# A change to a kernel

A Trainium2 kernel in Tile. Each change is traced through the code before it is run; then its result is given, and at the end why.

## The kernel

This version passes the check below. Parts that the changes do not touch are left out, as marked.

~~~python
import itertools
import math
from contextlib import ExitStack, nullcontext
import numpy as np
import concourse.bass as bass
import concourse.tile as tile
from concourse import mybir
from concourse.ap import dram_disjoint_views
from concourse.masks import make_identity
# ... lines 10 to 15 stand in the diff
OP = mybir.AluOpType
PSUM = bass.MemoryType.PSUM
DRAM = bass.MemoryType.DRAM
P = 128
M0, M1 = 64, 32
V = 3 * M1
F = M0 + V
NT = 3
GB = 6
NTAB = 4
AHEAD = 3
WT = 3
WN = 32
BW = 25
WP = 2
NBIN = 256
CAP = 512
DW = 24
GN = 500
GP = 512
# ... lines 36 to 41 stand in the diff
    return n + P
@with_exitstack
def gnn_kernel(ctx: ExitStack, tc: tile.TileContext, a: dict, out: bass.AP):
    nc = tc.nc
    x = a["x"]
    N = x.shape[0]
    ET = a["src"].shape[1]
    E = ET * P
    T1W = F + M1 + 3 * M0
    oC1, oS1, oB1 = 0, M1, M1 + F
    ROWS = -(-(N + P + 1) // P) * P
    const = ctx.enter_context(tc.tile_pool(name="const", bufs=1))
    dram = ctx.enter_context(tc.tile_pool(name="dram", bufs=1, space=DRAM))
    T1 = dram.tile([ROWS, T1W], F32, name="T1")
    T0 = dram.tile([N + DW, 5 * F], F32, name="T0s")
    NG = -(-N // GN)
    hT = dram.tile([NG, F, GP], F32, name="hT")
    hX = dram.tile([NG, 3, M0, GP], BF16, name="hX")
    hV = dram.tile([NG, 3, 2 * M1, GP], BF16, name="hV")
    xs = dram.tile([N, F], F32, name="xs")
    hs = dram.tile([N, F], F32, name="hs")
    msgs = dram.tile([E + CAP, F + 1], F32, name="msgs")
    agg = [dram.tile([ROWS, F], F32, name=f"wagg{j}") for j in range(2)]
    ident = const.tile([P, P], F32, name="ident")
    make_identity(nc, ident)
    zero = const.tile([P, 400], F32, name="zero")
# ... lines 68 to 72 left out
        for lo, hi, s in scales:
# ... lines 74 to 77 left out
    def index(pool, n):
        t = pool.tile([P, ET], I32, name=n + "_i")
        nc.sync.dma_start(t, a[n])
        return t
    def edge_attr(pool):
        t = pool.tile([P, ET, 4], F32, name="attr")
        nc.sync.dma_start(t, a["attr4"])
        return t
    def iota(name, pattern, base, step, dtype=F32, pool=const):
        t = pool.tile([P] + [c for _, c in pattern], dtype, name=name)
        nc.gpsimd.iota(t, pattern=pattern, base=base, channel_multiplier=step,
                       allow_small_or_imprecise_dtypes=True)
# ... lines 90 to 96 stand in the diff
    pair_i = const.tile([P, NP], I32, name="pair_i")
    nc.scalar.dma_start(pair_i, a["pairs"].to_broadcast([P, NP]))
# ... lines 99 to 104 stand in the diff
    start_f = const.tile([P, NBIN], F32, name="start_f")
    start_i = const.tile([1, NBIN], I32, name="start_i")
    def check(cp, cpp):
        nc.sync.dma_start(src_i, a["src"])
        dst_i = index(cp, "dst")
        src_f = cp.tile([P, ET], F32, name="src_f")
        nc.vector.tensor_copy(src_f, src_i)
        q_i = cp.tile([P, ET], I32, name="q_i")
        r = cp.tile([P, ET], F32, name="r")
        r2 = cp.tile([P, ET], F32, name="r2")
# ... lines 115 to 117 left out
        nc.vector.scalar_tensor_tensor(r, qb, -float(BW), src_f, op0=OP.mult, op1=OP.add)
        nc.vector.tensor_single_scalar(r2, r, 0.0, op=OP.is_lt)
        nc.vector.tensor_sub(qb, qb, r2)
        nc.vector.tensor_single_scalar(r2, r, float(BW), op=OP.is_ge)
        nc.vector.tensor_add(qb, qb, r2)
        nc.vector.tensor_copy(q_i, qb)
        EP = -(-ET // 8) * 8
# ... lines 125 to 128 left out
        for j, (op, v) in enumerate(((OP.arith_shift_right, 4), (OP.bitwise_and, 15))):
            nc.vector.tensor_single_scalar(dig, q_i, v, op=op)
            nc.vector.tensor_copy(digb[:, :ET], dig)
            o = cp.tile([P, EP // 8, 16, 8], BF16, name="dig0") if j == 0 else \
                cp.tile([P, 16, EP // 8, 8], BF16, name="dig1")
# ... lines 134 to 164 left out
        base_f = cp.tile([P, NW], F32, name="base_f")
        nc.vector.tensor_copy(base_f, base_i)
        pair_f = cp.tile([P, NP], F32, name="pair_f")
# ... lines 168 to 176 left out
        nc.vector.tensor_tensor(rel[:, :full].rearrange("p (w t) -> p w t", t=WT),
                                dst_f[:, :full].rearrange("p (w t) -> p w t", t=WT),
                                base_f[:, :ET // WT, None].to_broadcast([P, ET // WT, WT]), op=OP.subtract)
        if full < ET:
            nc.vector.tensor_scalar_sub(rel[:, full:], dst_f[:, full:], base_f[:, NW - 1:NW])
        nc.vector.tensor_tensor(r.rearrange("p (w t) -> p w t", t=WP), dst_f.rearrange("p (w t) -> p w t", t=WP),
                                pair_f[:, :, None].to_broadcast([P, NP, WP]), op=OP.subtract)
        bad = cp.tile([P, ET], F32, name="bad")
        nc.vector.tensor_single_scalar(bad, rel, 0.0, op=OP.is_lt)
        for v, lim, op in ((rel, WN - 1, OP.is_gt), (r, DW - 1, OP.is_gt), (r, 0, OP.is_lt)):
            nc.vector.scalar_tensor_tensor(bad, v, float(lim), bad, op0=op, op1=OP.add)
        nc.vector.scalar_tensor_tensor(bad, dst_f, float(N), bad, op0=OP.is_lt, op1=OP.mult)
        near = cp.tile([P, NW], F32, name="near")
# ... lines 190 to 228 stand in the diff
        for b, (c, rows) in enumerate(bl):
            nc.tensor.transpose(p[:w, c:c + rows], h[:rows, b, lo:hi], ident[:rows, :rows])
        t = pool.tile([w, 4 * P], F32, name=name)
        n = sum(bl[-1])
        nc.scalar.copy(t[:, :n], p[:w, :n])
# ... lines 234 to 243 stand in the diff
            if hi > lo and rows:
                d = rows_of(tab, r0 + lo * P, (hi - lo) * rows, rows)
                if store:
                    eng.dma_start(d, t[:rows, lo:hi])
                else:
                    eng.dma_start(t[:rows, lo:hi], d)
# ... lines 250 to 256 stand in the diff
            hi = min(lo + P, ROWS)
# ... lines 258 to 343 stand in the diff
            row = iota("row", [[0, 1]], 0, 1, pool=wp)
            upto = wp.tile([P, P], BF16, name="upto")
            every = wp.tile([P, P], F16, name="every")
            less = wp.tile([P, P], F32, name="less")
            nc.vector.tensor_scalar(less, lane, row, None, op0=OP.is_gt)
            nc.vector.scalar_tensor_tensor(upto, ident, float(OWN), less, op0=OP.mult, op1=OP.add)
            nc.gpsimd.memset(every, 1.0)
            off = wp.tile([P, 1], F32, name="off")
            nc.gpsimd.memset(off, -float(OWN))
            lo_i = wp.tile([P, NBIN], I32, name="lo_i")
            hi_i = wp.tile([P, NBIN], I32, name="hi_i")
# ... lines 355 to 357 left out
            lo_f = wp.tile([P, NBIN], F32, name="lo_f")
            hi_f = wp.tile([P, NBIN], F32, name="hi_f")
            nc.vector.tensor_copy(lo_f, lo_i)
            nc.vector.tensor_copy(hi_f, hi_i)
            seen = deep.tile([P, NBIN], F16, name="seen")
            nc.vector.scalar_tensor_tensor(seen, lo_f, row, hi_f, op0=OP.is_gt, op1=OP.add)
            views = dram_disjoint_views(msgs, NV)
            G = 2 * WP
# ... lines 366 to 376 stand in the diff
                                  .to_broadcast([DW, 5, nb]))
                wide[b] = dstb, attb
            def load(i):
                t0, nt = steps[i]
                if t0 % CB == 0:
# ... lines 382 to 390 stand in the diff
                made[i] = [tws]
            def sides(i):
                t0, nt = steps[i]
                dstb, attb = wide[t0 // CB]
                ds, hots = [], []
                for w in range(t0 // WP, (t0 + nt) // WP):
                    o = (w * WP % CB) * P
                    d = pool.tile([5 * DW, WP, P], F32, name="d", bufs=6)
                    nc.vector.scalar_tensor_tensor(d.rearrange("p t e -> p (t e)"), dstb[:, o:o + WP * P],
                                                   pairl[:5 * DW, w:w + 1], attb[:, o:o + WP * P],
                                                   op0=OP.is_equal, op1=OP.mult)
                    ds.append(d)
                for t in range(t0, t0 + nt):
                    hot = deep.tile([P, NBIN], BF16, name="hot")
                    nc.vector.tensor_scalar(hot, binb, qb[:, t:t + 1], None, op0=OP.is_equal)
                    before = state["seen"]
                    state["seen"] = deep.tile([P, NBIN], F16, name="seen")
                    nc.vector.tensor_tensor(state["seen"], before, hot, op=OP.add)
                    hots.append((before, hot))
                made[i] += [ds, hots]
# ... lines 411 to 435 stand in the diff
                for j in range(nt):
                    nc.gpsimd.indirect_dma_start(
                        out=views[(t0 + j) % NV][:, :], out_offset=bass.IndirectOffsetOnAxis(ap=pos_i[:, j:j + 1], axis=0),
                        in_=rec[:, j], in_offset=None)
            with tc.manual_schedule(engines={mybir.EngineType.PE, mybir.EngineType.DVE, mybir.EngineType.Activation}):
                n = len(steps)
                for i in range(3):
                    load(i)
                for i in range(n + 2):
                    if i + 3 < n:
                        load(i + 3)
                    if i < n:
                        sides(i)
                    if 0 <= i - 1 < n:
# ... lines 450 to 455 stand in the diff
            pool = s.enter_context(tc.tile_pool(name="u", bufs=1))
            two = s.enter_context(tc.tile_pool(name="u2", bufs=2))
            recs = s.enter_context(tc.tile_pool(name="ur", bufs=3))
            wide = s.enter_context(tc.tile_pool(name="ux", bufs=2))
            prod = s.enter_context(tc.tile_pool(name="prod", bufs=4))
            pair = s.enter_context(tc.tile_pool(name="pair", bufs=5))
            pprod = s.enter_context(tc.tile_pool(name="pprod", bufs=2))
            py = s.enter_context(tc.tile_pool(name="py", bufs=2, space=PSUM))
            pu = s.enter_context(tc.tile_pool(name="pu", bufs=1, space=PSUM))
            pt = s.enter_context(tc.tile_pool(name="pt", bufs=2, space=PSUM))
            f0, f1 = 1.0 / math.sqrt(5120.0), 1.0 / 64.0
            def scaled(name, scale):
                t = weight(wp, name)
# ... lines 469 to 495 left out
            mv = wp.tile([P, 4, 2], F32, name="umv")
            nc.gpsimd.memset(mv, 0.0)
            eps = wp.tile([P, 1], F32, name="eps")
            nc.gpsimd.memset(eps, EPS)
            last = []
            quads = [(g, q) for g, (_, n) in enumerate(groups) for q in range(0, n // BW, 4)]
            got = {}
            def fetch(k):
# ... lines 504 to 508 left out
                for b in range(nq):
                    with tc.issue_after(last[-1]) if last else nullcontext():
                        at = nc.sync.value_load(start_i[0:1, b0 + b:b0 + b + 1], min_val=0, max_val=E)
                    last.append(nc.sync.dma_start(got[g, q][:, b], msgs[bass.ds(at, CAP), :]
                                                  .rearrange("(p i) f -> p i f", i=4)).ins)
            def sums(g, a):
                r0, n = groups[g]
                qs = [(q, min(4, n // BW - q)) for q in range(0, n // BW, 4)]
                hots, ags = [], []
                def ones(q, nq):
                    rl = two.tile([P, 4, 4], F32, name="rl")
                    nc.scalar.activation(rl[:, :nq], got[g, q][:, :nq, :, F], AF.Copy, scale=-1.0,
                                         bias=float(r0 + q * BW))
# ... lines 522 to 542 left out
                    p = pt.tile([P, 4 * P], F32, name="ptr")
# ... lines 544 to 565 left out
                        p = pt.tile([P, 4 * P], F32, name="ptr")
# ... lines 567 to 592 left out
            class Group:
# ... lines 594 to 613 left out
                    xb = self.early[c] = wide.tile([P, 2, 4 * P], F32, name="xb")
# ... lines 615 to 633 left out
                            pr = prod.tile([P, 3, 4 * P], F32, name="pr")
# ... lines 635 to 669 left out
                def back(self):
                    r0, n = self.r0, self.n
                    bl = blocks_of(n)
                    nb, most = len(bl), bl[0][1]
# ... lines 674 to 678 left out
                    xo = pool.tile([P, 4, F], F32, name="uxo")
# ... lines 680 to 682 left out
                    ps = {}
# ... lines 684 to 686 left out
                            p = ps[b] = pt.tile([P, 4 * P], F32, name="ptr")
# ... lines 688 to 694 left out
                    st = pool.tile([P, 4, 6], F32, name="st")
# ... lines 696 to 700 left out
                    sd = pool.tile([P, 4], F32, name="sd")
# ... lines 702 to 704 left out
                    rs = pool.tile([P, 4], F32, name="rs")
                    nc.vector.reciprocal(rs[:most, :nb], sd[:most, :nb])
                    nm = pool.tile([P, 2, 4], F32, name="unm")
                    for b in range(nb):
                        nc.scalar.activation(nm[:most, 0, b:b + 1], mv[:most, b, 0:1], AF.Copy,
                                             scale=rs[:most, b:b + 1])
                    nc.scalar.mul(nm[:most, 1, :nb], nm[:most, 0, :nb], -1.0)
                    h = pool.tile([P, 4, F], F32, name="uh")
                    for b, (_, rows) in enumerate(bl):
                        nc.scalar.activation(h[:rows, b], xo[:rows, b], AF.Relu,
                                             bias=nm[:rows, 1, b:b + 1], scale=rs[:rows, b:b + 1])
# ... lines 716 to 721 left out
                        p = pt.tile([P, 4 * P], F32, name="ptr")
# ... lines 723 to 729 left out
                    for b in range(nb + 1):
                        if b < nb:
                            c, rows = bl[b]
                            p = ps[b] = pt.tile([P, 4 * P], F32, name="ptr")
                            nc.tensor.matmul(p[:rows, 0:96], ts[0][:, c:c + rows], n0, start=True, stop=True)
                            nc.tensor.matmul(p[:rows, 96:384], ts[1][:, c:c + rows], n1, start=True, stop=True)
                        if b:
                            c, rows = bl[b - 1]
                            tt = pool.tile([P, T1W], F32, name="utt", bufs=2)
                            nc.scalar.copy(tt[:rows], ps.pop(b - 1)[:rows, :T1W])
                            nc.sync.dma_start(T1[r0 + c:r0 + c + rows, :], tt[:rows])
                        yield
            eng = mybir.EngineType
            with tc.manual_schedule(engines={eng.PE, eng.DVE, eng.Activation, eng.Pool}):
                R = len(plan)
                stream = [(g, kind, c) for g in range(len(groups)) for kind, c in plan]
# ... lines 746 to 751 stand in the diff
                    if grp.done():
                        backs.append(grp.back())
                        next(backs[-1])
                for k in range(3):
                    fetch(k)
                gs = {0: Group(0)}
                for _ in gs[0].sums:
# ... lines 759 to 764 stand in the diff
                        gs[rows[0][1]].repeat(rows.pop(0)[2])
                    while early and early[0][0] <= i + 2 and early[0][1] == g:
                        gs[g].ahead(early.pop(0)[2])
                    if r == 2:
                        while queue and queue[0][2] is not gs[g]:
                            pop()
                    for item in gs[g].first(kind, c):
                        queue.append((g, i + later[kind], gs[g], item))
# ... lines 773 to 775 left out
                    while queue and queue[0][1] <= i and queue[0][2].begun:
                        pop()
                    for _ in range((2, 2, 0, 1)[r % 4] if r >= 3 and g + 1 < len(groups) else 0):
                        next(gs[g + 1].sums, end)
                    for _ in range((1, 2, 0, 1)[r % 4]):
                        while backs and next(backs[0], end) is end:
                            backs.pop(0)
                    if r == R - 1 and g + 1 < len(groups):
                        for _ in gs[g + 1].sums:
# ... lines 785 to 791 stand in the diff
    def early(pool):
        e = {"blk": {}, "attr": {}, "pool": pool}
        K = GB * 16
        rad = e["rad"] = pool.tile([K + 1, GB * F], F32, name="wrad")
        for r in (slice(0, K), slice(K, K + 1)):
            nc.scalar.dma_start(rad[r], a["rad"][r])
        def piece(k, pool):
            t0 = k * CH * GB
            nt = min(CH * GB, ET - t0)
# ... lines 801 to 812 left out
    def windows(e):
        with ExitStack() as s:
# ... lines 815 to 818 left out
            pm = s.enter_context(tc.tile_pool(name="wpm", bufs=2, space=PSUM))
            pa = s.enter_context(tc.tile_pool(name="wpa", bufs=1, space=PSUM))
# ... lines 821 to 824 left out
            state = {}
# ... lines 826 to 835 left out
            def gate(u):
# ... lines 837 to 840 left out
                ps = []
# ... lines 842 to 848 left out
            def messages(u, ps):
# ... lines 850 to 866 left out
                tb = pool.tile([P, GB, 3, M0], F32, name="wtb")
# ... lines 868 to 926 left out
    def last():
        with tc.tile_pool(name="fw", bufs=1) as wp, tc.tile_pool(name="f", bufs=3) as pool, \
                tc.tile_pool(name="fp1", bufs=2, space=PSUM) as pt, tc.tile_pool(name="fp2", bufs=2, space=PSUM) as pm:
# ... lines 930 to 950 left out
    def general():
        with ExitStack() as gs:
            const = gs.enter_context(tc.tile_pool(name="gconst", bufs=1))
            keep = gs.enter_context(tc.tile_pool(name="gkeep", bufs=1))
            parts(const, keep)
    def parts(const, keep):
# ... lines 957 to 961 left out
        NG = -(-NB // 4)
        T0 = dram.tile([ROWS, T0W], F32, name="gT0")
        T1 = dram.tile([ROWS, T1W], F32, name="gT1")
        agg = [[dram.tile([ROWS, F], F32, name=f"agg{l}_{j}") for j in range(NTAB)] for l in range(2)]
        idx_i = {k: index(const, k) for k in ("src", "dst")}
        rowno = const.tile([P, 1], F32, name="rowno")
        nc.gpsimd.iota(rowno, pattern=[[0, 1]], base=N, channel_multiplier=1,
                       allow_small_or_imprecise_dtypes=True)
# ... lines 970 to 980 left out
        def norm_relu(pool, xt, dst, nb, rows):
            mv = pool.tile([P, 4, 2], F32, name="mv")
            st = pool.tile([P, 4, 6], F32, name="st")
            for b in range(nb):
                nc.vector.bn_stats(st[:rows, b], xt[:rows, b])
                nc.vector.bn_aggr(mv[:rows, b], st[:rows, b])
            sd = pool.tile([P, 4], F32, name="sd")
            nc.vector.tensor_scalar_add(sd[:rows, :nb], mv[:rows, :nb, 1], EPS)
            nc.scalar.activation(sd[:rows, :nb], sd[:rows, :nb], AF.Sqrt)
            rs = pool.tile([P, 4], F32, name="rs")
            nc.vector.reciprocal(rs[:rows, :nb], sd[:rows, :nb])
            nm = pool.tile([P, 4], F32, name="nm")
            nc.vector.scalar_tensor_tensor(nm[:rows, :nb], mv[:rows, :nb, 0], -1.0, rs[:rows, :nb],
                                           op0=OP.mult, op1=OP.mult)
            for b in range(nb):
                nc.scalar.activation(dst[:rows, b], xt[:rows, b], AF.Relu,
                                     bias=nm[:rows, b:b + 1], scale=rs[:rows, b:b + 1])
        def transposed(pool, psum, h, nb, rows, lo, hi, name, eng):
            p = psum.tile([P, 4 * P], F32, name="ptr")
# ... lines 1000 to 1011 left out
        with tc.tile_pool(name="pwp", bufs=1) as pwp:
# ... lines 1013 to 1019 left out
        groups = []
        for g in range(NG):
            r0 = g * 4 * P
# ... lines 1023 to 1029 left out
        for tab, w in ((T0, T0W), (T1, T1W)):
            for lo in range(N, ROWS, P):
                hi = min(lo + P, ROWS)
                for c in range(0, w, 400):
                    nc.scalar.dma_start(tab[lo:hi, c:min(c + 400, w)], zero[:hi - lo, :min(400, w - c)])
        with tc.tile_pool(name="a", bufs=2) as pool, tc.tile_pool(name="ap1", bufs=2, space=PSUM) as pt, \
                tc.tile_pool(name="ap2", bufs=2, space=PSUM) as pm:
            for g, r0, n, nb, rows in groups:
                xt = pool.tile([P, 4, F], F32, name="xt", bufs=3)
                nc.sync.dma_start(xt[:rows, :nb], rows_of(x, r0, n, rows))
                h = hh[g]
                norm_relu(pool, xt, h, nb, rows)
                nc.vector.tensor_add(xh[g][:rows], xt[:rows, :nb], h[:rows])
                s = transposed(pool, pt, h, nb, rows, 0, M0, "sT", "v")
                v = transposed(pool, pt, h, nb, rows, M0, F, "vT", "s")
                tt = pool.tile([P, 4, T0W], F32, name="tt")
                for b in range(nb):
                    c = slice(b * rows, (b + 1) * rows)
                    pp = pm.tile([P, 1024], F32, name="pp")
                    for lo, lhs, w in ((0, s, m0[:, 0:64]), (64, v, m1[:, 0:96]),
                                       (160, s, m0[:, 64:128]), (224, v, m1[:, 96:192]),
                                       (512, s, m0[:, 128:160]), (544, v, m1[:, 192:384])):
                        nc.tensor.matmul(pp[:rows, lo:lo + w.shape[1]], lhs[:, c], w, start=True, stop=True)
                    nc.vector.tensor_copy(tt[:rows, b, 0:oC0], pp[:rows, 0:oC0])
# ... lines 1054 to 1060 stand in the diff
            oC, oB = (oC0, oB0) if layer == 0 else (oC1, oB1)
            frm, to = ("dst", "src") if layer == 0 else ("src", "dst")
            cs, cv = (3, 0) if layer == 0 else (0, 1)
            with ExitStack() as s:
                once = s.enter_context(tc.tile_pool(name="once", bufs=1))
                attr = edge_attr(once)
                ixf = once.tile([P, ET], F32, name="ixf")
                nc.vector.tensor_copy(ixf, idx_i[to])
                sp = once.tile([P, ET], F32, name="sp")
                nc.vector.tensor_scalar(sp, ixf, -1.0, rowno, op0=OP.mult, op1=OP.add)
# ... lines 1071 to 1107 left out
                for u, (t0, nt) in enumerate(tiles):
# ... lines 1109 to 1113 left out
                    same = pool.tile([P, NT, P], F32, name="same")
# ... lines 1115 to 1132 left out
                    tb = pool.tile([P, NT, 3, M0], F32, name="tmpb")
# ... lines 1134 to 1167 left out
        with ExitStack() as s:
            wp = s.enter_context(tc.tile_pool(name="wp", bufs=1))
            pool = s.enter_context(tc.tile_pool(name="c", bufs=1))
            two = s.enter_context(tc.tile_pool(name="c2", bufs=2))
            prod = s.enter_context(tc.tile_pool(name="prod", bufs=6))
            py = s.enter_context(tc.tile_pool(name="py", bufs=4, space=PSUM))
            pu = s.enter_context(tc.tile_pool(name="pu", bufs=1, space=PSUM))
            pt = s.enter_context(tc.tile_pool(name="pt", bufs=2, space=PSUM))
            def big(name, shape, lo, hi, src, scale):
# ... lines 1177 to 1190 left out
            pick = wp.tile([V, V, M1], F32, name="pick")
            nc.vector.tensor_copy(pick, ident[:V, :V, None].to_broadcast([V, V, M1]))
            d0 = wp.tile([P, 2, M0], F32, name="d0")
            nc.vector.tensor_copy(d0, ident[:, None, M0:P].to_broadcast([P, 2, M0]))
            d1 = wp.tile([V, 3, 4, M1], F32, name="d1")
            for k in range(3):
                nc.vector.tensor_copy(d1[:, k], ident[:V, None, M1 * k:M1 * k + M1].to_broadcast([V, 4, M1]))
            s0 = wp.tile([P, 62 + P], F32, name="s0")
            nc.gpsimd.memset(s0, 0.0)
            for i in range(2):
                nc.gpsimd.memset(s0[64 * i:64 * i + 64, 62 + i:63 + i], 1.0)
            s1 = wp.tile([P, 92 + V], F32, name="s1")
            nc.gpsimd.memset(s1, 0.0)
# ... lines 1204 to 1210 stand in the diff
                h = hh[g]
                xan = pool.tile([P, 4, P], F32, name="xan")
                a1n = pool.tile([P, 4, V], F32, name="a1n")
                nc.scalar.copy(xan[:rows, :nb, 0:M0], h[:rows, :, 0:M0])
                nc.vector.tensor_add(xan[:rows, :nb, M0:P], A[:, :, 0:M0], B[:, :, 0:M0])
                nc.vector.tensor_add(a1n[:rows, :nb], A[:, :, M0:F], B[:, :, M0:F])
                xa = transposed(two, pt, xan, nb, rows, 0, P, "xa", "s")
                x1 = transposed(two, pt, h, nb, rows, M0, F, "x1", "s")
                a1 = transposed(pool, pt, a1n, nb, rows, 0, V, "a1", "s")
                def spread(where, name, pickd, src):
                    p = pt.tile([P, 4 * P], F32, name="ptr")
# ... lines 1222 to 1229 left out
            def products(sides, between):
# ... lines 1231 to 1255 left out
                for i, (w, rhs, after) in enumerate(steps):
# ... lines 1257 to 1259 left out
                    for other, o, sw in after:
                        pr = prod.tile([P, 4 * P], F32, name="pr")
# ... lines 1262 to 1275 left out
            def back(u0, u1, g, r0, n, nb, rows):
# ... lines 1277 to 1279 left out
                    p = pt.tile([P, 4 * P], F32, name="ptr")
# ... lines 1281 to 1284 left out
                sT = transposed(pool, pt, h, nb, rows, 0, M0, "sT", "s")
                vT = transposed(pool, pt, h, nb, rows, M0, F, "vT", "s")
                tt = pool.tile([P, 4, T1W], F32, name="tt")
                for b in range(nb):
                    c = slice(b * rows, (b + 1) * rows)
                    p = pt.tile([P, 4 * P], F32, name="ptr")
# ... lines 1291 to 1295 left out
            sides, rest = front(*groups[0]), lambda: None
            for i, g in enumerate(groups):
# ... lines 1298 to 1300 left out
                rest = lambda u=u, g=g: back(*u, *g)
# ... lines 1302 to 1306 left out
        with tc.tile_pool(name="f", bufs=3) as pool, tc.tile_pool(name="fp1", bufs=2, space=PSUM) as pt, \
                tc.tile_pool(name="fp2", bufs=2, space=PSUM) as pm:
            for g, r0, n, nb, rows in groups:
                A, B = load_agg(pool, 1, r0, n, nb, rows)
# ... lines 1311 to 1313 left out
                sT = transposed(pool, pt, h, nb, rows, 0, M0, "sT", "s")
                vT = transposed(pool, pt, h, nb, rows, M0, F, "vT", "s")
                for b in range(nb):
                    c = slice(b * rows, (b + 1) * rows)
                    p = pm.tile([P, F], F32, name="pl")
                    nc.tensor.matmul(p[:rows, 0:M0], sT[:, c], ls, start=True, stop=True)
                    nc.tensor.matmul(p[:rows, M0:F], vT[:, c], lv, start=True, stop=True)
# ... lines 1321 to 1330 stand in the diff
        with tc.tile_pool(name="early", bufs=1) as pool:
            e = early(pool)
            update()
            windows(e)
        last()
    with branch.Else():
        general()
def _layout(i):
    i = {k: np.asarray(v) for k, v in i.items()}
    n, e = i["x"].shape[0], i["src"].shape[0]
    nt = -(-e // P)
    perm = np.concatenate([np.arange(M0)] + [M0 + np.arange(M1) * 3 + k for k in range(3)])
    def padded(v, rows, fill):
        r = np.full((rows,) + v.shape[1:], fill, v.dtype)
        r[:len(v)] = v
        return r
    def diagonal(*blocks):
        r = []
        for w in blocks:
            m = np.zeros((3, w.shape[0], 3, w.shape[1]), w.dtype)
            for k in range(3):
                m[k, :, k] = w
            r.append(m.reshape(3 * w.shape[0], 3 * w.shape[1]))
        return np.concatenate(r, 1)
    L0 = {k[7:]: v for k, v in i.items() if k.startswith("L0_gnn_")}
    L1 = {k[7:]: v for k, v in i.items() if k.startswith("L1_gnn_")}
    o = {"x": i["x"][:, perm]}
    for k in ("src", "dst"):
# ... lines 1359 to 1365 stand in the diff
    nq = -(-nt // GB)
    e16 = padded(i["edge_attr_16"], nt * P, 0).reshape(nt, P, 16).transpose(1, 0, 2)
    full = np.zeros((P, nq * GB, 16), e16.dtype)
    full[:, :nt] = e16
    t16 = np.ones((GB * 16 + 1, nq, P), e16.dtype)
    t16[:-1] = full.reshape(P, nq, GB * 16).transpose(2, 1, 0)
    o["attr16"] = t16
    o["m0"] = np.concatenate([L0["wm000"][:, 0], L0["lm0"], L0["wm011"][:, 0]], 1)
    o["m1"] = diagonal(L0["wm101"][:, 0], L0["lm1"], L0["wm110"][:, 0])
    o["fs0"] = np.concatenate([L0["lm0"], L0["wm000"][:, 0], L0["wm011"][:, 0]], 1)
# ... lines 1376 to 1416 left out
~~~

## The check

Each version is built for the chip and then run in the instruction-level simulator with its race detector on. The run must end, and the outputs must be finite and agree with the reference within bounds. A version can fail by a data race, a semaphore race, a deadlock, NaN or inf, wrong values, a read of memory that it has not written, or a refusal by the build. The simulator fills memory that was never written with NaN and refuses most reads of bytes that still belong to an earlier tile. Tile gives a tile its slot at its first write; tiles of one tag take their slots in the order in which the code first writes them, while other ready work may be reordered; a deadlock over slots is found when the kernel is built. The race detector takes semaphore waits and drains, with what follows from them, as order. Queue order serves between TensorE's matmuls and transposes, except in the row-tile case below; on another engine it does not order a compute instruction's write after an earlier compute instruction's read, whatever the distance. It also counts as data races, when nothing orders them, two engines on one PSUM bank and 32-partition quadrant, reads included; two matmuls from different row tiles of one tiling mode into one bank and quadrant; and two Pool instructions in which different Q7 cores both read or both write the same 16 partitions, the cores being counted from each operand's start partition. A wait on an engine's compute instruction covers its earlier compute instructions. Most reads of SBUF or PSUM bytes last written under another tensor's name are refused, padding included.

## Change 1, to the kernel above

~~~diff
--- before.py
+++ after.py
@@ -10,6 +10,7 @@
 from concourse._compat import with_exitstack
 F32 = mybir.dt.float32
 I32 = mybir.dt.int32
+I16 = mybir.dt.int16
 BF16 = mybir.dt.bfloat16
 F16 = mybir.dt.float16
 AF = mybir.ActivationFunctionType
@@ -36,6 +37,7 @@
 OWN = 1 << 17
 NV = 16
 CH = 2
+SLACK = 96
 CW = 4
 EPS = 1e-5
 def pad_row(n):
@@ -90,7 +92,7 @@
         return t
     NW, NP = -(-ET // WT), -(-ET // WP)
     NB = N // BW
-    assert E + CAP < OWN
+    assert E + CAP < OWN and N + 2 * P < 1 << 15
     assert NB * BW == N and NB <= NBIN and ET % WP == 0 and GN % (4 * BW) == 0
     base_i = const.tile([P, NW], I32, name="base_i")
     nc.scalar.dma_start(base_i, a["heads"].to_broadcast([P, NW]))
@@ -99,6 +101,10 @@
     rel = const.tile([P, ET], F32, name="rel")
     lane = iota("lane", [[1, P]], 0, 0)
     fits_i = const.tile([1, 1], I32, name="fits_i")
+    def even(tiles):
+        return -(-N * tiles // ET)
+    def bounds(w, tiles):
+        return max(0, min(N - 1, even(tiles) * w - SLACK)), min(N - 1, even(tiles) * w + SLACK)
     src_i = const.tile([P, ET], I32, name="src_i")
     qb = const.tile([P, ET], F32, name="qb")
     pairl = const.tile([P, NP], F32, name="pairl")
@@ -190,39 +196,26 @@
         nc.vector.tensor_sub(near[:, :NW - 2], base_f[:, 2:], base_f[:, :NW - 2])
         nc.vector.tensor_single_scalar(near[:, :NW - 2], near[:, :NW - 2], float(WN), op=OP.is_lt)
         nc.vector.tensor_single_scalar(zb[:, :NB], counts[:, :NB], float(CAP), op=OP.is_gt)
-        tot = cp.tile([P, 3], F32, name="tot")
+        tot = cp.tile([P, 5], F32, name="tot")
+        for j, (v, n, t) in enumerate(((base_f, NW, WT), (pair_f, NP, WP))):
+            off = iota(f"off{j}", [[even(t), n]], 0, 0, pool=cp)
+            nc.vector.tensor_sub(off, v, off)
+            o2 = cp.tile([P, n], F32, name=f"offb{j}")
+            nc.vector.tensor_single_scalar(o2, off, float(SLACK), op=OP.is_gt)
+            nc.vector.scalar_tensor_tensor(off, off, -float(SLACK), o2, op0=OP.is_lt, op1=OP.add)
+            nc.vector.tensor_reduce(tot[:, 3 + j:4 + j], off, mybir.AxisListType.X, OP.add)
         nc.vector.tensor_reduce(tot[:, 0:1], bad, mybir.AxisListType.X, OP.add)
         nc.vector.tensor_reduce(tot[:, 1:2], near[:, :NW - 2], mybir.AxisListType.X, OP.add)
         nc.vector.tensor_reduce(tot[:, 2:3], zb[:, :NB], mybir.AxisListType.X, OP.add)
         one = cp.tile([P, 1], F32, name="one")
         nc.gpsimd.memset(one, 1.0)
-        fp = cpp.tile([1, 3], F32, name="fp", tag="small")
+        fp = cpp.tile([1, 5], F32, name="fp", tag="small")
         nc.tensor.matmul(fp, one, tot, start=True, stop=True)
         fs = cp.tile([1, 1], F32, name="fs")
         nc.vector.tensor_reduce(fs, fp, mybir.AxisListType.X, OP.add)
         nc.vector.tensor_single_scalar(fits_i, fs, 0.0, op=OP.is_equal)
     def rows_of(t, r0, n, rows):
         return t[r0:r0 + n].rearrange("(b p) f -> p b f", p=rows)
-    def norm_relu(pool, xt, dst, bl):
-        nb, most = len(bl), bl[0][1]
-        mv = pool.tile([P, 4, 2], F32, name="mv")
-        st = pool.tile([P, 4, 6], F32, name="st")
-        if bl[-1][1] < most:
-            nc.gpsimd.memset(mv[:, nb - 1], 0.0)
-        for b, (_, rows) in enumerate(bl):
-            nc.vector.bn_stats(st[:rows, b], xt[:rows, b])
-            nc.vector.bn_aggr(mv[:rows, b], st[:rows, b])
-        sd = pool.tile([P, 4], F32, name="sd")
-        nc.vector.tensor_scalar_add(sd[:most, :nb], mv[:most, :nb, 1], EPS)
-        nc.scalar.activation(sd[:most, :nb], sd[:most, :nb], AF.Sqrt)
-        rs = pool.tile([P, 4], F32, name="rs")
-        nc.vector.reciprocal(rs[:most, :nb], sd[:most, :nb])
-        nm = pool.tile([P, 4], F32, name="nm")
-        nc.vector.scalar_tensor_tensor(nm[:most, :nb], mv[:most, :nb, 0], -1.0, rs[:most, :nb],
-                                       op0=OP.mult, op1=OP.mult)
-        for b, (_, rows) in enumerate(bl):
-            nc.scalar.activation(dst[:rows, b], xt[:rows, b], AF.Relu,
-                                 bias=nm[:rows, b:b + 1], scale=rs[:rows, b:b + 1])
     def transposed(pool, psum, h, bl, lo, hi, name):
         p = psum.tile([P, 4 * P], F32, name="ptr")
         w = hi - lo
@@ -234,10 +227,10 @@
         return t
     def clear(tab):
         flat = tab.rearrange("(p r) f -> p (r f)", p=P)
-        w = flat.shape[1]
-        k = next(k for k in range(1, w) if w % k == 0 and w // k <= 400)
-        nc.sync.dma_start(flat.rearrange("p (k c) -> p k c", k=k),
-                          zero[:, None, :w // k].to_broadcast([P, k, w // k]))
+        for lo in range(0, flat.shape[1], 400):
+            hi = min(lo + 400, flat.shape[1])
+            nc.scalar.dma_start(flat[:, lo:hi], zero[:, :hi - lo])
+            yield
     def transfer(eng, tab, t, r0, n, store=False):
         f = n // P
         for lo, hi, rows in ((0, f, P), (f, f + 1, n - f * P)):
@@ -250,7 +243,7 @@
     def blocks_of(n):
         return [(c, min(P, n - c)) for c in range(0, n, P)]
     groups = [(r0, min(GN, N - r0)) for r0 in range(0, N, GN)]
-    def tables(wp, pool, pt, pm):
+    def zeros():
         for lo in range(0, 5 * F, 400):
             nc.scalar.dma_start(T0[N:N + DW, lo:lo + 400], zero[:DW, :400])
         for lo in range(N, ROWS, P):
@@ -258,86 +251,110 @@
             nc.scalar.dma_start(T1[lo:hi, :], zero[:hi - lo, :T1W])
         nc.scalar.dma_start(msgs[E:E + CAP, :].rearrange("(p i) f -> p i f", p=P),
                             zero[:, None, :F + 1].to_broadcast([P, 4, F + 1]))
+    def table_weights(wp):
         s0 = weight(wp, "fs0", [(0, 64, c8), (64, 160, c96)])
         v0 = weight(wp, "fv0", [(0, 96, c32), (96, 192, c96), (192, 384, i3 * c96)])
-        stage = []
-        for i in range(3):
-            t = wp.tile([P, 22 * F + M0], F32, name=f"tt{i}")
-            nc.gpsimd.memset(t, 0.0)
-            stage.append(t)
-        starts = list(range(0, N, 4 * P))
-        xts = {}
-        def load(g):
-            xts[g] = pool.tile([P, 4, F], F32, name="xt", bufs=6)
-            transfer(nc.sync, x, xts[g], starts[g], min(4 * P, N - starts[g]))
-        for g in range(min(5, len(starts))):
-            load(g)
-        for g, r0 in enumerate(starts):
-            if g + 5 < len(starts):
-                load(g + 5)
-            n = min(4 * P, N - r0)
-            bl = blocks_of(n)
-            xt = xts.pop(g)
-            h = pool.tile([P, 4, F], F32, name="h")
-            norm_relu(pool, xt, h, bl)
-            xo = pool.tile([P, 4, F], F32, name="xo")
-            for b, (_, rows) in enumerate(bl):
-                nc.gpsimd.tensor_tensor(xo[:rows, b], xt[:rows, b], h[:rows, b], op=OP.add)
-            transfer(nc.gpsimd, xs, xo, r0, n, store=True)
-            ps = pt.tile([P, 4 * P], F32, name="ptr")
-            pv = pt.tile([P, 4 * P], F32, name="ptr")
+        eps = wp.tile([P, 1], F32, name="teps")
+        nc.gpsimd.memset(eps, EPS)
+        mv = wp.tile([P, 4, 2], F32, name="tmv")
+        nc.gpsimd.memset(mv, 0.0)
+        return s0, v0, eps, mv
+    def table_load(pool, g):
+        r0, n = groups[g]
+        xt = pool.tile([P, 4, F], F32, name="xt", bufs=3)
+        transfer(nc.sync, x, xt, r0, n)
+        return xt
+    def table(g, xt, weights, tt, pool, pa):
+        s0, v0, eps, mv = weights
+        r0, n = groups[g]
+        bl = blocks_of(n)
+        nb, most = len(bl), bl[0][1]
+        st = pool.tile([P, 4, 6], F32, name="tst")
+        for b, (_, rows) in enumerate(bl):
+            nc.vector.bn_stats(st[:rows, b], xt[:rows, b])
+        for b, (_, rows) in enumerate(bl):
+            nc.vector.bn_aggr(mv[:rows, b], st[:rows, b])
+        yield
+        sd = pool.tile([P, 4], F32, name="tsd")
+        nc.scalar.activation(sd[:most, :nb], mv[:most, :nb, 1], AF.Sqrt, bias=eps[:most])
+        yield
+        rs = pool.tile([P, 4], F32, name="trs")
+        nc.vector.reciprocal(rs[:most, :nb], sd[:most, :nb])
+        nm = pool.tile([P, 4], F32, name="tnm")
+        nc.vector.scalar_tensor_tensor(nm[:most, :nb], mv[:most, :nb, 0], -1.0, rs[:most, :nb],
+                                       op0=OP.mult, op1=OP.mult)
+        yield
+        h = pool.tile([P, 4, F], F32, name="th")
+        for b, (_, rows) in enumerate(bl):
+            nc.scalar.activation(h[:rows, b], xt[:rows, b], AF.Relu, bias=nm[:rows, b:b + 1],
+                                 scale=rs[:rows, b:b + 1])
+        yield
+        xo = pool.tile([P, 4, F], F32, name="txo")
+        for lo, hi, rows in ((0, nb - 1, P), (nb - 1, nb, bl[-1][1])):
+            nc.vector.tensor_add(xo[:rows, lo:hi], xt[:rows, lo:hi], h[:rows, lo:hi])
+        side = []
+        for lo, hi, tab in ((0, M0, hX), (M0, F, hV)):
+            w, wq = hi - lo, tab.shape[2]
+            ps = pa.tile([P, 4 * P], F32, name="tptr")
             for b, (c, rows) in enumerate(bl):
-                nc.tensor.transpose(ps[:M0, c:c + rows], h[:rows, b, 0:M0], ident[:rows, :rows])
-                nc.tensor.transpose(pv[:V, c:c + rows], h[:rows, b, M0:F], ident[:rows, :rows])
-            s = pool.tile([M0, 4 * P], F32, name="sT")
-            v = pool.tile([V, 4 * P], F32, name="vT")
-            nc.vector.tensor_copy(s[:, :n], ps[:M0, :n])
-            nc.scalar.copy(v[:, :n], pv[:V, :n])
-            parts = [pool.tile([M0, 4 * P], BF16, name=f"s{j}") for j in range(3)]
-            rest = pool.tile([M0, 4 * P], F32, name="rest")
-            nc.scalar.copy(parts[0][:, :n], ps[:M0, :n])
-            nc.gpsimd.tensor_tensor(rest[:, :n], s[:, :n], parts[0][:, :n], op=OP.subtract)
-            nc.gpsimd.tensor_copy(parts[1][:, :n], rest[:, :n])
-            nc.gpsimd.tensor_tensor(parts[2][:, :n], rest[:, :n], parts[1][:, :n], op=OP.subtract)
-            vparts = [pool.tile([2 * M1, 4 * P], BF16, name=f"v{j}") for j in range(3)]
-            vrest = pool.tile([2 * M1, 4 * P], F32, name="vrest")
-            nc.scalar.copy(vparts[0][:, :n], pv[:2 * M1, :n])
-            nc.vector.tensor_tensor(vrest[:, :n], pv[:2 * M1, :n], vparts[0][:, :n], op=OP.subtract)
-            nc.scalar.copy(vparts[1][:, :n], vrest[:, :n])
-            nc.vector.tensor_tensor(vparts[2][:, :n], vrest[:, :n], vparts[1][:, :n], op=OP.subtract)
-            cut = min(GN - r0 % GN, n)
-            for lo, hi in ((0, cut), (cut, n)):
-                if hi > lo:
-                    q, c = divmod(r0 + lo, GN)
-                    nc.scalar.dma_start(hT[q, 0:M0, c:c + hi - lo], s[:, lo:hi])
-                    nc.scalar.dma_start(hT[q, M0:F, c:c + hi - lo], v[:, lo:hi])
-                    for j in range(3):
-                        nc.gpsimd.dma_start(hX[q, j, :, c:c + hi - lo], parts[j][:, lo:hi])
-                        nc.gpsimd.dma_start(hV[q, j, :, c:c + hi - lo], vparts[j][:, lo:hi])
-            tt = stage[g % 3]
-            tb = tt[:, :20 * F].rearrange("p (b j f) -> p b j f", b=4, j=5)
-            td = tt[:, 2 * F + M0:2 * F + M0 + 20 * F].rearrange("p (b c) -> p b c", b=4)
-            for b, (c, rows) in enumerate(bl):
-                pp = pm.tile([P, 1024], F32, name="pp")
-                nc.tensor.matmul(pp[:rows, 0:160], s[:, c:c + rows], s0, start=True, stop=True)
-                nc.tensor.matmul(pp[:rows, 512:896], v[:, c:c + rows], v0, start=True, stop=True)
-                nc.vector.tensor_copy(tb[:rows, b, 0:2, 0:M0], pp[:rows, 0:128].rearrange("p (j f) -> p j f", j=2))
-                nc.scalar.copy(td[:rows, b, 0:3 * 192].rearrange("p (k c) -> p k c", k=3)[:, :, 0:M1],
-                               pp[:rows, None, 128:160].to_broadcast([rows, 3, M1]))
-                nc.vector.tensor_copy(tb[:rows, b, 2:5, 0:M0],
-                                      pp[:rows, 704:896].rearrange("p (j f) -> p j f", j=3))
-                nc.scalar.copy(tb[:rows, b, 0:2, M0:F], pp[:rows, 512:704].rearrange("p (j f) -> p j f", j=2))
-            transfer(nc.sync, T0, tt[:, :20 * F].rearrange("p (b c) -> p b c", b=4), r0, n, store=True)
-        for t in agg:
-            clear(t)
+                nc.tensor.transpose(ps[:w, c:c + rows], h[:rows, b, lo:hi], ident[:rows, :rows])
+            yield
+            if lo == 0:
+                transfer(nc.scalar, xs, xo, r0, n, store=True)
+            t = pool.tile([w, 4 * P], F32, name=f"tT{lo}")
+            parts = pool.tile([wq, 3, 4 * P], BF16, name=f"tP{lo}")
+            nc.scalar.copy(t[:, :n], ps[:w, :n])
+            nc.scalar.copy(parts[:, 0, :n], ps[:wq, :n])
+            yield
+            nc.vector.tensor_tensor(ps[:wq, :n], ps[:wq, :n], parts[:, 0, :n], op=OP.subtract)
+            yield
+            nc.scalar.copy(parts[:, 1, :n], ps[:wq, :n])
+            yield
+            nc.vector.tensor_tensor(parts[:, 2, :n], ps[:wq, :n], parts[:, 1, :n], op=OP.subtract)
+            yield
+            nc.scalar.dma_start(hT[g, lo:hi, :n], t[:, :n])
+            nc.scalar.dma_start(tab[g, :, :, :n].rearrange("i u n -> u i n"), parts[:, :, :n])
+            side.append(t)
+        s, v = side
+        tb = tt[:, :20 * F].rearrange("p (b j f) -> p b j f", b=4, j=5)
+        td = tt[:, 2 * F + M0:2 * F + M0 + 20 * F].rearrange("p (b c) -> p b c", b=4)
+        for b, (c, rows) in enumerate(bl):
+            p0 = pa.tile([P, 4 * P], F32, name="tptr")
+            nc.tensor.matmul(p0[:rows, 0:160], s[:, c:c + rows], s0, start=True, stop=True)
+            p1 = pa.tile([P, 4 * P], F32, name="tptr")
+            nc.tensor.matmul(p1[:rows, 0:384], v[:, c:c + rows], v0, start=True, stop=True)
+            yield
+            nc.vector.tensor_copy(tb[:rows, b, 0:2, 0:M0], p0[:rows, 0:128].rearrange("p (j f) -> p j f", j=2))
+            nc.scalar.copy(td[:rows, b, 0:3 * 192].rearrange("p (k c) -> p k c", k=3)[:, :, 0:M1],
+                           p0[:rows, None, 128:160].to_broadcast([rows, 3, M1]))
+            nc.vector.tensor_copy(tb[:rows, b, 2:5, 0:M0], p1[:rows, 192:384].rearrange("p (j f) -> p j f", j=3))
+            nc.scalar.copy(tb[:rows, b, 0:2, M0:F], p1[:rows, 0:192].rearrange("p (j f) -> p j f", j=2))
+            yield
+        transfer(nc.scalar, T0, tt[:, :20 * F].rearrange("p (b c) -> p b c", b=4), r0, n, store=True)
     def scatter():
         with ExitStack() as s:
             wp = s.enter_context(tc.tile_pool(name="sw", bufs=1))
+            ta = s.enter_context(tc.tile_pool(name="sa", bufs=1))
             big = s.enter_context(tc.tile_pool(name="sb", bufs=2))
             pool = s.enter_context(tc.tile_pool(name="se", bufs=3))
             deep = s.enter_context(tc.tile_pool(name="sd", bufs=16))
-            pc = s.enter_context(tc.tile_pool(name="spc", bufs=4, space=PSUM))
-            pm = s.enter_context(tc.tile_pool(name="spm", bufs=2, space=PSUM))
+            pc = s.enter_context(tc.tile_pool(name="spc", bufs=3, space=PSUM))
+            pm = s.enter_context(tc.tile_pool(name="spm", bufs=3, space=PSUM))
+            pa = s.enter_context(tc.tile_pool(name="spa", bufs=2, space=PSUM))
+            weights = table_weights(wp)
+            stage = []
+            for i in range(2):
+                t = wp.tile([P, 22 * F + M0], F32, name=f"tt{i}")
+                nc.gpsimd.memset(t, 0.0)
+                stage.append(t)
+            xts = {g: table_load(ta, g) for g in range(1, 3)}
+            def nodes():
+                for g in range(1, len(groups)):
+                    yield from table(g, xts.pop(g), weights, stage[g % 2], ta, pa)
+                    if g + 2 < len(groups):
+                        xts[g + 2] = table_load(ta, g + 2)
+                    state["nodes"] = sum(groups[g])
+                state["nodes"] = N + DW
             bins = iota("bins", [[1, NBIN]], 0, 0, pool=wp)
             binb = wp.tile([P, NBIN], BF16, name="binb")
             nc.vector.tensor_copy(binb, bins)
@@ -366,11 +383,12 @@
             CB = 4 * G
             steps = [(t, min(G, ET - t)) for t in range(0, ET, G)]
             made, counted, wide = {}, {}, {}
-            state = {"seen": seen, "last": None}
+            state = {"seen": seen, "last": None, "nodes": groups[0][1]}
+            rest = nodes()
             def block(b):
                 t0 = b * CB
                 nb = min(CB, ET - t0) * P
-                dstb = big.tile([5 * DW, CB * P], I32, name="dstb")
+                dstb = big.tile([5 * DW, CB * P], I16, name="dstb")
                 nc.sync.dma_start(dstb[:, :nb], a["dstrow"][0:1, t0 * P:t0 * P + nb].to_broadcast([5 * DW, nb]))
                 attb = big.tile([5 * DW, CB * P], F32, name="attb")
                 nc.sync.dma_start(attb[:, :nb], a["attr5"][None, :, t0 * P:t0 * P + nb]
@@ -382,9 +400,12 @@
                     block(t0 // CB)
                 tws = []
                 for w in range(t0 // WP, (t0 + nt) // WP):
+                    lo, hi = bounds(w, WP)
+                    while state["nodes"] < hi + DW:
+                        next(rest, None)
                     tw = pool.tile([5 * DW, F], F32, name="tw", bufs=10)
                     with tc.issue_after(state["last"]) if state["last"] else nullcontext():
-                        at = nc.sync.value_load(pair_i[0:1, w:w + 1], min_val=0, max_val=N - 1)
+                        at = nc.sync.value_load(pair_i[0:1, w:w + 1], min_val=lo, max_val=hi)
                     state["last"] = nc.sync.dma_start(tw, T0[bass.ds(at, DW), :]
                                                       .rearrange("n (j f) -> (n j) f", j=5)).ins
                     tws.append(tw)
@@ -411,25 +432,26 @@
             def count(i):
                 t0, nt = steps[i]
                 tws, ds, hots = made.pop(i)
-                pr = pm.tile([P, G, 256], F32, name="pmsg")
-                ranks = []
+                prs, ranks = [], []
                 for j, (before, hot) in enumerate(hots):
                     if j % 2 == 0:
                         rank = pc.tile([P, 2, NBIN], F32, name="rank")
+                        prs.append(pm.tile([P, 2, 256], F32, name="pmsg"))
                     nc.tensor.matmul(rank[:, j % 2], every, before, start=True, stop=False)
                     nc.tensor.matmul(rank[:, j % 2], upto, hot, start=False, stop=True)
-                    nc.tensor.matmul(pr[:, j, :F], ds[j // WP][:, j % WP], tws[j // WP], start=True, stop=True)
+                    nc.tensor.matmul(prs[-1][:, j % 2, :F], ds[j // WP][:, j % WP], tws[j // WP], start=True, stop=True)
                     ranks.append(rank[:, j % 2])
-                counted[i] = pr, ranks
+                counted[i] = prs, ranks
             def send(i):
                 t0, nt = steps[i]
-                pr, ranks = counted.pop(i)
+                prs, ranks = counted.pop(i)
                 rec = pool.tile([P, G, F + 1], F32, name="rec", bufs=6)
                 pos = pool.tile([P, G], F32, name="pos", bufs=6)
                 junk = pool.tile([P, NBIN], BF16, name="junk")
                 for j, rank in enumerate(ranks):
                     nc.scalar.activation(junk, rank, AF.Relu, bias=off, accum_out=pos[:, j:j + 1])
-                nc.scalar.copy(rec[:, :nt, 0:F], pr[:, :nt, 0:F])
+                    if j % 2:
+                        nc.scalar.copy(rec[:, j - 1:j + 1, 0:F], prs[j // 2][:, :, 0:F])
                 pos_i = pool.tile([P, G], I32, name="pos_i", bufs=6)
                 nc.vector.tensor_copy(pos_i[:, :nt], pos[:, :nt])
                 nc.vector.tensor_copy(rec[:, :nt, F], src_i[:, t0:t0 + nt])
@@ -450,6 +472,8 @@
                         count(i - 1)
                     if 0 <= i - 2 < n:
                         send(i - 2)
+                    for _ in range(3 if i < 8 else 2):
+                        next(rest, None)
     def update():
         with ExitStack() as s:
             wp = s.enter_context(tc.tile_pool(name="uw", bufs=1))
@@ -746,6 +770,7 @@
                 rows = [(i, g, c[1]) for i, (g, kind, c) in enumerate(stream) if kind == "v" and c[0] == 0]
                 early = list(rows)
                 queue, backs, end = [], [], object()
+                clears = itertools.chain(*(clear(t) for t in agg))
                 def pop():
                     _, _, grp, item = queue.pop(0)
                     grp.second(*item)
@@ -759,6 +784,8 @@
                     pass
                 for i, (g, kind, c) in enumerate(stream):
                     r = i % R
+                    if r % 8 == 6:
+                        next(clears, end)
                     if r == 3 and g + 1 < len(groups):
                         gs[g + 1] = Group(g + 1)
                     while rows and rows[0][0] <= i + 7 and rows[0][1] in gs:
@@ -785,7 +812,7 @@
                             pass
                 while queue:
                     pop()
-                for t in backs:
+                for t in backs + [clears]:
                     for _ in t:
                         pass
     tiles = [(t, min(NT, ET - t)) for t in range(0, ET, NT)]
@@ -1054,7 +1081,8 @@
                     nc.scalar.copy(tt[:rows, b, oC0:T0W], pp[:rows, 512:512 + T0W - oC0])
                 nc.sync.dma_start(rows_of(T0, r0, n, rows), tt[:rows, :nb])
             for j in range(NTAB):
-                clear(agg[0][j])
+                for _ in clear(agg[0][j]):
+                    pass
         tiles = [(t, min(NT, ET - t)) for t in range(0, ET, NT)]
         def edges(layer):
             tab, W = (T0, T0W) if layer == 0 else (T1, T1W)
@@ -1204,7 +1232,8 @@
             for i in range(4):
                 nc.gpsimd.memset(s1[32 * i:32 * i + 32, 92 + i:93 + i], 1.0)
             for j in range(NTAB):
-                clear(agg[1][j])
+                for _ in clear(agg[1][j]):
+                    pass
             def front(g, r0, n, nb, rows):
                 cols = nb * rows
                 A, B = load_agg(pool, 0, r0, n, nb, rows)
@@ -1321,10 +1350,14 @@
                     nc.vector.tensor_add(xh[g][:rows, b], xh[g][:rows, b], p[:rows])
                 nc.sync.dma_start(rows_of(out, r0, n, rows), xh[g][:rows])
     with tc.tile_pool(name="aw", bufs=1) as wp, tc.tile_pool(name="a", bufs=2) as pool, \
-            tc.tile_pool(name="ap1", bufs=2, space=PSUM) as pt, tc.tile_pool(name="ap2", bufs=2, space=PSUM) as pm:
+            tc.tile_pool(name="ap1", bufs=2, space=PSUM) as pt:
         with tc.tile_pool(name="chk", bufs=1) as cp, tc.tile_pool(name="chkp", bufs=1, space=PSUM) as cpp:
             check(cp, cpp)
-            tables(wp, pool, pt, pm)
+            zeros()
+            tt = wp.tile([P, 22 * F + M0], F32, name="tt")
+            nc.gpsimd.memset(tt, 0.0)
+            for _ in table(0, table_load(pool, 0), table_weights(wp), tt, pool, pt):
+                pass
     fits = nc.values_load(fits_i[0:1, 0:1], min_val=0, max_val=1)
     with tc.If(fits == 1) as branch:
         scatter()
@@ -1359,7 +1392,7 @@
         o[k] = padded(i[k], nt * P, pad_row(n)).reshape(nt, P).T
     o["heads"] = o["dst"][:1, ::WT]
     o["pairs"] = o["dst"][:1, ::WP]
-    o["dstrow"] = padded(i["dst"], nt * P, pad_row(n))[None]
+    o["dstrow"] = padded(i["dst"], nt * P, pad_row(n)).astype(np.int16)[None]
     a4 = padded(i["edge_attr_4"], nt * P, 0)
     o["attr5"] = np.concatenate([np.ones((1, nt * P), a4.dtype), a4[:, 3:4].T, a4[:, 0:3].T])
     o["attr4"] = padded(i["edge_attr_4"], nt * P, 0).reshape(nt, P, 4).transpose(1, 0, 2)
~~~

### Trace

1. The hunks in order.
 - `I16`, `SLACK = 96`, a wider assert, `even()` and `bounds()`.
 - `check`: `off0/off1`, `offb0/offb1`, `tot` to 5 columns, `fp` to [1,5].
 - The outer `norm_relu` is removed, and `clear` becomes a generator of 400-column DMAs on the scalar queue.
 - `tables` splits into `zeros`, `table_weights`, `table_load` and the generator `table`, with groups of 500 rows and PSUM tag `tptr`.
 - `scatter`: pool `sa`, PSUM 3+3+2, two stages `tt0/tt1`, generator `nodes()`, `dstb` as int16, bounded `value_load`, `pmsg` as [P,2,256], and 2 or 3 `next(rest)` per step.
 - `update`: `clears`. `general`: loops over `clear`. The front: group 0 only. `_layout`: `dstrow` as int16.

2. `check`. `iota(f"off{j}", [[even(t), n]], 0, 0, pool=cp)` fills [P,n] before `tensor_sub(off, v, off)`. `v` is `base_f` (copied from `base_i`) or `pair_f`, whose fill is left out, but both already feed the subtractions printed above. The columns 3 and 4 of `tot` are written by the two reduces and 0 to 2 by the old ones, so the matmul over [P,5] reads only written bytes. `fp` is 20 bytes in one bank.

3. Does the runtime test cover the bounds given to `value_load`? `fits` demands |pair − even(2)·w| ≤ 96 for every w. `bounds` gives the same interval clamped to 0..N−1, and a pair value lies in that range. So in the taken branch at ∈ [lo, hi]. Data that drift further go to `general()`, which computes the same function.

4. Are T0 rows written before a `tw` load reads them? Group 0 is stored in front of the branch, hence `"nodes": groups[0][1]`. For w = 0, hi = 96 and the need is 120 rows: met by 500. For a middle w with even·w = 400, hi + DW = 520 > 500: `while state["nodes"] < hi + DW: next(rest, None)` makes sure that group 1 has run to its final `transfer(nc.scalar, T0, ...)`, and only after it is nodes = 1000 set. For the last w, hi + DW is at most N + 23. After the last group nodes = N, then `N + DW`, so the loop ends. Rows N..N+23 come from `zeros()`. The read is traced after the write, so Tile adds the semaphore whether it tracks the row range or the whole tensor.

5. Is `rest` drained before `update` reads xs, hT, hX and hV? For the last pair even·(NP−1)+96 ≥ N−1 as long as even(2) ≤ 97, since even(2)·NP ≥ N. Then hi = N−1 and the loop drains the generator to `N + DW`. With N ≤ 6400 and hundreds of tiles that holds; N and ET themselves are not printed.

6. `table`, group of 500: blocks 128,128,128,116. `xt` is filled by `transfer` with 3 blocks of 128 and one of 116. `mv` is zeroed once, so `mv[:128, :4, 1]` has no unwritten rows. `xo` is added as 0:3 on 128 rows and 3:4 on 116. A last group of one block would give the empty slice 0:0; whether one exists depends on N, which is not shown. The subtraction `ps[:wq] - parts[:, 0]` has one PSUM input and a 4-byte PSUM output, which the Trainium skill's PSUM page allows for VectorE. The bf16 outputs go to SBUF.

7. Layout. `td` starts at 2F+64 = 384, with k at 384+192k; the diagonal place 160(2+k)+64+32k is the same number. `p1` columns 192:384 replace old `pp` 704:896 and 0:192 replace 512:704. The output is 384 fp32 = 1536 bytes, one bank. `hX` and `hV` both have 64 at shape[2], matching `parts`. Columns 0..n−1 of each group are those the old `divmod` split wrote.

8. PSUM conflicts. `p0` is read by DVE and ACT, and so are `ps` stages. The Trainium skill (PSUM page) calls such a pair a collision, but Tile orders same-bank pairs of two engines within a tensor with semaphores, and separate tiles hold separate banks. Scatter banks: `rank` is 2·256·4 = 2048 bytes, ×3; `pmsg` 2048, ×3; `tptr` 2048, ×2: 8 in all. The front drops the four banks of `ap2`, so it shrinks.

9. Slots: is three enough for `rank` and `pmsg`? Each step takes two of each, and `count(i-1)` is written before `send(i-2)`. At i = 2, count(0) holds slots 0 and 1; count(1) takes slot 2 at j = 0, then at j = 2 needs slot 0 back. Its readers are the ACT instructions of `send(0)`, later in the text. PE order waits there, while ACT has in front of `send(0)` only work whose PE inputs precede count(1). `send(0)` needs only count(0). Its j = 0, 1 activations free the rank slot and the copy at j = 1 frees `pmsg`. PE then goes on. A middle trip is the same: the table items from `load(i+3)` have their PE parts before `count(i-1)`, and those after `send` stand behind it in ACT order. Per-engine order is fixed but engines are independent, so no cycle forms.

10. Other slots. `tw`: steps i−1..i+3 hold 5·2 = 10, as `bufs=10`. `xt`: groups 1 and 2 first, group 3 on the third slot, group 4 after group 1's readers are done. `tptr` with two slots: each side's tile, then p0/p1 per block, all consumed before the next pair. The two `tt` stages are reused by g+2 with the store's WAR tracked. The single-slot tiles in `sa` follow text order.

11. `send`: `if j % 2` copies [P,2,160] from `prs[j // 2]`. A last step of nt = 2 has one pair, since `ET % WP == 0`. Both halves of `pmsg` are written. The second `start=True` clears bits of a finished group only.

12. `dstb` int16: the DMA has int16 on both sides, no cast. Largest value N+128 < 32768 by the assert. VectorE converts integers to fp32 and compares with `pairl` exactly.

13. `clear`: flat width is ROWS/128·160; each piece ≤ 400 reads the filled `zero`. `for t in backs + [clears]` drains it before `windows(e)` uses `agg`. No printed line of `scatter` or `update` reads `agg`.

14. Space in scatter: added 2·14336 + about 23 KiB + 2 KiB of weights − 8 KiB from `dstb`, about 46 KiB on roughly 90 KiB plus constants; well under 208 KiB.

15. Nothing found is certain to fail. The riskiest new access is the `tw` read of T0 amid running stores, closed by the `while state["nodes"] < hi + DW` loop together with the `SLACK` test. The next is the three-slot PSUM rotation, closed by ACT's independence. What remains open is an unseen size and how the builder treats the late release. The forecast is a pass.

Verdict before the run: it passes the check (chance of passing: 80 in 100).

### Result

The version passed the check. It also gave the right result on a Trainium2 chip.

## Why change 1 passed

A near version deadlocked:

~~~text
DeadlockException: Deadlock detected!
Tile rank_881 (needed by I-883, InstMatmult from kernel.py::440) is waiting for a slot of tag 'rank' (without tag= or offset=, a tile's tag is its name) of pool 'spc' (bufs=3); all of that tag's slots are held by rank_788, rank_796, rank_873.
Tile tw_936 (needed by I-946, InstDMACopy from kernel.py::409) is waiting for a slot of tag 'tw' (without tag= or offset=, a tile's tag is its name) of pool 'se' (bufs=10); all of that tag's slots are held by tw_597, tw_608, tw_619, tw_669, tw_680, tw_746, tw_757, tw_831, tw_842, tw_925.
[cut]
~~~

From that version to this one:

~~~diff
--- before.py
+++ after.py
@@ -471,8 +471,8 @@
                     if 0 <= i - 1 < n:
                         count(i - 1)
+                    if 0 <= i - 2 < n:
+                        send(i - 2)
                     for _ in range(3 if i < 8 else 2):
                         next(rest, None)
-                    if 0 <= i - 2 < n:
-                        send(i - 2)
     def update():
         with ExitStack() as s:
~~~

The tightest place is tag `rank` with `bufs=3`. Each `count` takes two slots, so its second `rank` needs one that only the ACT reads of the previous step's `send` give back. Under `manual_schedule` PE, DVE and Activation keep text order.

In this version `send(i - 2)` stands directly after `count(i - 1)`. Table work drawn inside `load(i + 3)` has its PE part before that count. The two or three `next(rest, None)` come after `send`. ACT therefore reaches the freeing `nc.scalar.activation(junk, rank, ...)` without needing PE work behind the blocked matmul.

In the near version the same `next(rest, None)` stood between `count` and `send`. They could trace table transposes or matmuls on PE behind the blocked count, and then `nc.scalar.copy` of their result on ACT ahead of `send`. PE waits for ACT's `send`, ACT for PE's table tile. The message fits: `rank_881` waits while `rank_788` and `rank_796` (likely the previous count's pair) and `rank_873` (likely its own first) hold all three. `tw_936` likely follows, since the stalled count cannot free its second `tw`. The message is cut, so the table instruction in the cycle is not named. The rule comes from the code's order and the build message.

The trace in hindsight. Step 9 decided it: "ACT has in front of `send(0)` only work whose PE inputs precede count(1)", which is exactly what the near version broke. Step 15 is false where it says the rotation is "closed by ACT's independence": ACT is just as independent in the near version, which deadlocks; the position of `send(i - 2)` before `next(rest, None)` closes it. The last sentence of step 9, "engines are independent, so no cycle forms", draws the same wrong inference. The result settles the doubt left in step 15 on "late release" of slots, and that the sizes not printed cause no failure here. "Hundreds of tiles" in step 5 and "roughly 90 KiB" in step 14 were guesses. The bank total of step 8, 3+3+2 = 8, and the ten `tw` slots of step 10 recount correctly.

To carry over. When background work is interleaved into a fixed-order PE/ACT pipeline with too few slots for two steps, check whether any of its PE-then-ACT pairs falls between the instruction that waits for a slot and the one on the other engine that frees it.
